# A change to a kernel

A Trainium2 kernel in raw Bass. Each change is traced through the code before it is run; then its result is given, and at the end why.

## The inputs

From the reference program:

~~~python
kernel_name = 'mk_perceiver_d2_seqx_r4_0a54f1'
~~~

The reference program's inputs, by name, type and shape:

~~~text
x: float32 [2, 256, 256]
ctx_1024: float32 [2, 4096, 256]
mask_BxS2_bk1: bool [2, 4096]
L0_xattn_Wq: float32 [256, 256]
L0_xattn_Wk: float32 [256, 256]
L0_xattn_Wv: float32 [256, 256]
L0_xattn_Wo: float32 [256, 256]
L0_attn_W_qkv: float32 [256, 768]
L0_attn_u_qkv: float32 [768]
L0_attn_sigma_qkv: float32 [1]
L0_attn_W_proj: float32 [256, 256]
L0_attn_u_proj: float32 [256]
L0_attn_sigma_proj: float32 [1]
L0_ffn_P_w: float32 [64, 256]
L0_ffn_U1: float32 [12, 64]
L0_ffn_U2: float32 [12, 64]
L0_ffn_U3: float32 [12, 64]
L0_ffn_W1: float32 [12, 256, 256]
L0_ffn_W2: float32 [12, 256, 256]
L0_ffn_b2: float32 [12, 256]
L1_xattn_Wq: float32 [256, 1024]
L1_xattn_bq: float32 [1024]
L1_xattn_Wk: float32 [256, 1024]
L1_xattn_bk: float32 [1024]
L1_xattn_Wv: float32 [256, 1024]
L1_xattn_bv: float32 [1024]
L1_xattn_Wo: float32 [1024, 256]
L1_xattn_bo: float32 [256]
L1_xattn_ln_gamma: float32 [256]
L1_xattn_ln_beta: float32 [256]
L1_attn_Wq: float32 [256, 256]
L1_attn_Wk: float32 [256, 256]
L1_attn_Wv: float32 [256, 256]
L1_attn_Wo: float32 [256, 256]
L1_ffn_w_gate: float32 [768, 256]
L1_ffn_w_up: float32 [768, 256]
L1_ffn_w_down: float32 [256, 768]
~~~

## The kernel

This version passes the check below. Parts that the changes do not touch are left out, as marked.

~~~python
import concourse.bass as bass
from concourse import mybir
from contextlib import ExitStack
F32 = mybir.dt.float32
F16 = mybir.dt.float16
BF16 = mybir.dt.bfloat16
U8 = mybir.dt.uint8
ALU = mybir.AluOpType
ACT = mybir.ActivationFunctionType
AX = mybir.AxisListType
P = 128
B = 2
SQ = 256
NT = B * SQ // P
TOK = B * SQ
D = 256
KT = D // P
SK = 4096
# ... lines 19 to 21 left out
def hold(eng, sem, value, passed):
    eng.wait_ge(sem, value)
    eng.sem_inc(passed, 1)
class Chip:
    def __init__(self, nc, ctx):
        self.nc, self.ctx, self.sems = nc, ctx, []
        self.sem_scope = ctx.enter_context(ExitStack())
        self.s_all = self.psum("s_all", 2048)
        self.s_ps = [self.s_all[:, 0:1024], self.s_all[:, 1024:2048]]
        self.s_banks = [self.s_all[:, i * 512:(i + 1) * 512] for i in range(4)]
        self.a_all, self.o_all = self.psum("a_all", 1024), self.psum("o_all", 1024)
        self.a_ps = [self.a_all[:, 0:512], self.a_all[:, 512:1024]]
        self.o_ps = [self.o_all[:, 0:512], self.o_all[:, 512:1024]]
        self.banks = [self.a_ps[0][:, :], self.a_ps[1][:, :], self.o_ps[0][:, :], self.o_ps[1][:, :],
                      *self.s_banks]
        self.x = self.sb("x", [P, NT, D], F32)
        self.xn = self.sb("xn", [P, NT, D], F32)
        self.xnT = self.sb("xnT", [P, KT, TOK], F32)
        self.ident = self.sb("ident", [P, P], F32)
        self.ones = self.sb("ones", [P, P], F32)
        self.half = self.sb("half", [P, 8], F32)
    def psum(self, name, cols):
        return self.ctx.enter_context(self.nc.psum_tensor(name, [P, cols], F32))
    def sb(self, name, shape, dt, scope=None):
        return (scope or self.ctx).enter_context(self.nc.sbuf_tensor(name, shape, dt))
    def sem(self, name):
        self.sems.append(self.sem_scope.enter_context(self.nc.semaphore(name)))
        return self.sems[-1]
# ... lines 50 to 69 left out
def load_constants(chip, x_dram, query_weight, context):
    nc = chip.nc
    loaded, made = chip.sem("x_loaded"), chip.sem("const_made")
    with nc.Block() as block:
        @block.sync
        def _(sp):
            sp.dma_start(chip.x[:], x_dram.rearrange("(t p) d -> p t d", p=P)).then_inc(loaded, 16)
            query_weight.loads(sp)
            context.first_loads(sp)
            sp.wait_ge(loaded, 16)
        @block.gpsimd
        def _(pool):
            pool.memset(chip.ones[:], 1.0).then_inc(made, 1)
            pool.memset(chip.half[:], -0.5).then_inc(made, 1)
            pool.memset(chip.ident[:], 0.0).then_inc(made, 1)
# ... lines 85 to 91 stand in the diff
        mv = chip.sb(f"{tag}_mv", [P, NT, 2], F32, scope)
        ve = chip.sb(f"{tag}_ve", [P, NT], F32, scope)
        rs = chip.sb(f"{tag}_rs", [P, NT], F32, scope)
        stats, var, rstd, xn_done, tr, tr_out = (
            chip.sem(f"{tag}_{n}") for n in ("stats", "var", "rstd", "xn", "tr", "trout"))
        with nc.Block() as block:
            @block.sync
            def _(sp):
                for p in after:
                    p.loads(sp)
            @block.vector
            def _(dve):
                for t in range(NT):
                    dve.bn_stats(st[:, t, :], chip.x[:, t, :]).then_inc(stats, 1)
                dve.wait_ge(stats, NT)
                for t in range(NT):
                    dve.bn_aggr(mv[:, t, :], st[:, t, :]).then_inc(stats, 1)
                dve.wait_ge(stats, 2 * NT)
                dve.tensor_scalar(ve[:], mv[:, :, 1], 1e-5, None, ALU.add).then_inc(var, 1)
                dve.wait_ge(rstd, 1)
# ... lines 112 to 125 stand in the diff
                        last = pe.transpose(chip.a_ps[k][:, t * P:(t + 1) * P],
                                            chip.xn[:, t, k * P:(k + 1) * P], chip.ident[:])
# ... lines 128 to 133 stand in the diff
    def __init__(self, chip, tag, scope, dram):
        self.src = dram.rearrange("(k p) n -> p k n", p=P)
        self.w = chip.sb(f"{tag}_pw", list(self.src.shape), F32, scope)
        self.loaded = chip.sem(f"{tag}_pld")
    def loads(self, sp):
        sp.dma_start(self.w[:], self.src).then_inc(self.loaded, 16)
    def work(self, pool):
        pass
class Context:
    def __init__(self, chip, scope, ctxT, weights, bias_k):
        self.weights, self.bias_k = weights, bias_k
        self.wf = [chip.sb(f"wf{i}", [P, KT, NH * hd], F32, scope) for i, hd in enumerate((16, 16, 64, 64))]
        self.bk = chip.sb("bk", [P, NH * 64 // P], F32, scope)
        self.cf = [chip.sb(f"cf{j}", [P, KT, CH], F32, scope) for j in range(2)]
        self.ctx_v = ctxT.rearrange("(k p) t -> p k t", p=P)
        self.bk_loaded = chip.sem("bk_loaded")
        self.w_loaded, self.c_loaded = [chip.sem(f"w_loaded{i}") for i in range(4)], [chip.sem(f"c_loaded{j}") for j in range(2)]
# ... lines 151 to 157 left out
def project_context(chip, context, mask, mask_out, scratch, beside):
# ... lines 159 to 173 left out
    with ExitStack() as scope:
# ... lines 175 to 193 left out
        def halves(j, n):
            l, kind, m, s = tiles[n]
            bank = chip.banks[(j * NTILE + n) % NB]
# ... lines 197 to 202 left out
        with nc.Block() as block:
            @block.sync
            def _(sp):
# ... lines 206 to 208 left out
                def step(it, j, last):
                    if not last:
                        hold(sp, c_lo, it * 2 + (j + 1), passed)
                        sp.dma_start(cf[j][:], ctx_v[:, :, bass.ds(it * (2 * CH) + (2 + j) * CH, CH)]).then_inc(c_loaded[j], 16)
                    def split(l, kind):
                        n = max(n for n, tile in enumerate(tiles) if tile[:2] == (l, kind))
                        hold(sp, lo_done, tile_no(it, j, n + 1) + NB, passed)
                    for l in range(2):
                        kd = scratch[l][0].rearrange("h (m p) t -> h p m t", p=P)
                        split(l, "k")
                        for h in range(2):
                            sp.dma_start(kd[h, :, :, bass.ds(it * (2 * CH) + j * CH, CH)], kst[l][h][j][:]).then_inc(stage_free[j], 16)
                        vd = scratch[l][1].rearrange("h p c e -> p h c e")
                        split(l, "v")
                        sp.dma_start(vd[:, :, bass.ds(it * (2 * SUB) + j * SUB, SUB), :], vst[l][j][:]).then_inc(stage_free[j], 16)
                with sp.Fori(0, PAIRS - 1) as it:
                    for j in range(2):
                        step(it, j, False)
# ... lines 227 to 267 left out
            def _(act):
                for i in range(4):
                    act.wait_ge(context.w_loaded[i], 16)
                    act.activation(wh[i][:], wf[i][:], ACT.Copy).then_inc(w_hi, 1)
                    if i == 1:
                        act.wait_ge(c_loaded[0], 16)
                        act.activation(chi[0][:], cf[0][:], ACT.Copy).then_inc(c_hi, 1)
                act.wait_ge(context.bk_loaded, 16)
                def step(it, j, last):
                    act.wait_ge(stage_free[j], it * (OUTS * 16) + 16)
                    for n, (l, kind, m, s) in enumerate(tiles):
                        if n == NTILE // 2 and not last:
                            act.wait_ge(c_loaded[1 - j], it * 16 + 16 * (1 + j))
                            act.activation(chi[1 - j][:], cf[1 - j][:], ACT.Copy).then_inc(c_hi, 1)
                        act.wait_ge(tile_ready, tile_no(it, j, n + 1))
                        src, hi, _lo = halves(j, n)
                        if l == 1 and kind == "k":
                            act.activation(hi, src, ACT.Identity, bias=bk[:, m:m + 1]).then_inc(hi_done, 1)
# ... lines 286 to 293 left out
            def _(dve):
# ... lines 295 to 303 left out
                def step(it, j, last):
                    for n, (l, kind, m, s) in enumerate(tiles):
# ... lines 306 to 309 left out
                        src, hi, lo = halves(j, n)
# ... lines 311 to 320 left out
def project_queries(chip, tag, weight, hd, q_dram):
    nc = chip.nc
    MT = NH * hd // P
    with ExitStack() as scope:
# ... lines 325 to 328 left out
        with nc.Block() as block:
            @block.sync
            def _(sp):
                qd = q_dram.rearrange("h (m p) t -> h p m t", p=P)
# ... lines 333 to 357 left out
class SmallCrossBuffers:
    def __init__(self, chip, tag, scope, q_dram, k_dram, v_dram):
        self.q_dram, self.k_dram, self.v_dram = q_dram, k_dram, v_dram
        self.k = [chip.sb(f"{tag}_k{w}", [P, SK // 2], F16, scope) for w in range(4)]
        self.qa = [chip.sb(f"{tag}_qa{w}", [P, SQ], F16, scope) for w in range(4)]
        self.qb = [chip.sb(f"{tag}_qb{w}", [P, SQ], F16, scope) for w in range(4)]
        self.v = [chip.sb(f"{tag}_v{w}", [P, SK // P, 33], F16, scope) for w in range(4)]
        self.vf = [chip.sb(f"{tag}_vf{w}", [P, SK // P, 32], F32, scope) for w in range(4)]
        self.loaded = [chip.sem(f"{tag}_ld{w}") for w in range(4)]
        self.rows_in = [chip.sem(f"{tag}_rows{w}") for w in range(4)]
    def load_rows(self, eng, w, mask_rows, key_rows, q_rows):
        b, half = w // 2, SK // 2
# ... lines 370 to 374 left out
    def load(self, eng, it, w):
        b, j, half = w // 2, w % 2, SK // 2
# ... lines 377 to 386 left out
def cross_attention_small(chip, tag, buffers, att, mask_rows, key_rows, q_rows, fold, after=()):
# ... lines 388 to 396 left out
    with ExitStack() as scope:
        kbuf, qa, qb, v, vf, loaded, rows_in = (buffers.k, buffers.qa, buffers.qb, buffers.v, buffers.vf,
# ... lines 399 to 403 left out
        ident = chip.sb(f"{tag}_ident", [P, P], F16, scope)
# ... lines 405 to 413 left out
        o_copied, x_ready, x_done, rd_done = (chip.sem(f"{tag}_{n}") for n in ("oc", "xr", "xd", "rdd"))
# ... lines 415 to 471 left out
        with nc.Block() as block:
# ... lines 473 to 487 left out
            def _(pe):
# ... lines 489 to 500 left out
                def chunk(u, place, a, n):
                    w, qt, c, h = a[1], n // 8, n // 2 % 4, n % 2
                    if n == 0:
                        pe.wait_ge(preset[w], PRESETS)
                        pe.wait_ge(rows_in[w], 16 * ROWS)
                        pe.wait_ge(loaded[w], a[0] * (16 * NLOAD) + 16 * NLOAD)
                    r = slice(64 * h, 64 * h + 64)
                    pe.matmul(bank(place)[:], qa[w][r, qt * P:(qt + 1) * P], kbuf[w][r, c * 512:(c + 1) * 512],
                              start=True, stop=True).then_inc(chunk_ready, 1)
# ... lines 510 to 652 left out
class WideCrossBuffers:
    def __init__(self, chip, tag, scope, q_dram, k_dram, v_dram):
        self.q_dram, self.k_dram, self.v_dram = q_dram, k_dram, v_dram
        self.k = [[chip.sb(f"{tag}_k{w}{part}", [P, SK // 2], F16, scope) for part in range(2)] for w in range(4)]
        self.q = [[chip.sb(f"{tag}_q{w}{part}", [P, SQ], F16, scope) for part in range(2)] for w in range(4)]
        self.v = [chip.sb(f"{tag}_v{w}", [P, SK // P, 129], F16, scope) for w in range(4)]
        self.k_loaded = [chip.sem(f"{tag}_kld{w}") for w in range(4)]
        self.q_loaded = [chip.sem(f"{tag}_qld{w}") for w in range(4)]
        self.v_loaded = [chip.sem(f"{tag}_vld{w}") for w in range(4)]
        self.qh = chip.sb(f"{tag}_qh", [P, NH * 64 // P, TOK], F16, scope)
        self.ql = chip.sb(f"{tag}_ql", [P, NH * 64 // P, TOK], F16, scope)
        self.hi, self.lo = chip.sem(f"{tag}_qhd"), chip.sem(f"{tag}_qlod")
        self.first_written, self.written = chip.sem(f"{tag}_qw0"), chip.sem(f"{tag}_qw")
    def loads(self, sp):
        self.load_keys(sp, 0, 0)
    def load_keys(self, eng, it, w):
        b, head, half = w // 2, bass.ds(it * 128 + (w % 2) * 64, 64), SK // 2
        for part in range(2):
# ... lines 671 to 675 left out
        for part in range(2):
# ... lines 677 to 683 left out
def project_queries_wide(chip, tag, weight, bias_q, buffers):
    nc = chip.nc
    MT = NH * 64 // P
    with ExitStack() as scope:
        w, qh, ql = weight.w, buffers.qh, buffers.ql
        bq = chip.sb(f"{tag}_bq", [P, MT], F32, scope)
        loaded, ready, hi, lo = chip.sem(f"{tag}_ld"), chip.sem(f"{tag}_rdy"), buffers.hi, buffers.lo
        with nc.Block() as block:
            @block.sync
            def _(sp):
                sp.dma_start(bq[:], bias_q).then_inc(loaded, 16)
                qd = buffers.q_dram.rearrange("h (m p) t -> h p m t", p=P)
# ... lines 696 to 727 left out
def cross_attention_wide(chip, tag, buffers, att):
# ... lines 729 to 735 left out
    with ExitStack() as scope:
# ... lines 737 to 777 left out
        with nc.Block() as block:
            @block.sync
            def _(sp):
                def turn(a):
                    i = a[1] % 2
                    sp.wait_ge(nm_done, nth(a, 1, 1))
                    for h in range(2):
                        sp.dma_start(qm[i][64 * h:64 * h + 1, :], nm[i][:]).then_inc(qm_turned, 16)
# ... lines 786 to 791 left out
                qd = buffers.q_dram.rearrange("h (m p) t -> h p m t", p=P)
# ... lines 793 to 896 left out
            def _(act):
                def turn(a):
                    i = a[1] % 2
                    act.wait_ge(nm_done, nth(a, 1, 1))
                    for h in range(2):
                        act.dma_start(qm[i][64 * h:64 * h + 1, :], nm[i][:]).then_inc(qm_turned, 16)
                def scaled(a):
# ... lines 904 to 906 left out
                    for t in range(2):
                        act.activation(att[:, 2 * b + t, bass.ds(a[0] * (2 * hd) + (a[1] % 2) * hd, hd)], ov[i][:, t, :], ACT.Copy,
                                       scale=rd[i][:, t:t + 1]).then_inc(att_done, 1)
# ... lines 910 to 978 left out
def rows_project(chip, tag, src, dims, weight, finish, bias_in=None, after=()):
    nc = chip.nc
    K = dims // P
    with ExitStack() as scope:
# ... lines 983 to 985 left out
        bias_ld, tr, tr_out, ready, done = (chip.sem(f"{tag}_{n}") for n in ("bld", "tr", "trout", "rdy", "done"))
# ... lines 987 to 1035 left out
class NormRows:
    def __init__(self, chip, scope, bo, gamma, beta):
        self.chip, self.src = chip, (bo, gamma, beta)
        self.rows = [chip.sb(f"nr_row{i}", [P, D], F32, scope) for i in range(3)]
        self.residual = chip.sb("nr_residual", [P, NT, D], F32, scope)
        self.shifted = chip.sb("nr_shifted", [P, NT, D], F32, scope)
        self.loaded, self.made = chip.sem("nr_ld"), chip.sem("nr_made")
# ... lines 1043 to 1051 left out
def normed_output(chip, tag, acc, rows):
    nc = chip.nc
    with ExitStack() as scope:
        st = chip.sb(f"{tag}_st", [P, NT, 6], F32, scope)
# ... lines 1056 to 1058 left out
        step, var, rstd = (chip.sem(f"{tag}_{n}") for n in ("step", "var", "rstd"))
# ... lines 1060 to 1082 left out
class SpectralScale:
    def __init__(self, chip, tag, scope, w_dram, n, u_dram, sp_dram, out):
        self.chip, self.n, self.out = chip, n, out
        self.w_dram, self.u_dram, self.sp_dram = w_dram, u_dram, sp_dram
        self.w = chip.sb(f"{tag}_w", [P, KT, n], F32, scope)
        self.u = chip.sb(f"{tag}_u", [P, n], F32, scope)
        self.prm = chip.sb(f"{tag}_prm", [P, 1], F32, scope)
        self.wu = chip.sb(f"{tag}_wu", [P, KT, n], F32, scope)
        self.a = chip.sb(f"{tag}_a", [P, KT], F32, scope)
        self.q = chip.sb(f"{tag}_q", [P, 8], F32, scope)
        self.loaded, self.step = chip.sem(f"{tag}_ld"), chip.sem(f"{tag}_step")
# ... lines 1094 to 1097 left out
    def work(self, pool):
        w, u, wu, a, q, n = self.w, self.u, self.wu, self.a, self.q, self.n
        done = 0
        def link(ins):
            nonlocal done
            done += 1
            ins.then_inc(self.step, 1)
            pool.wait_ge(self.step, done)
# ... lines 1106 to 1132 left out
def self_attention(chip, tag, weights, att, beside, scale=None, mask=None, spread=None, scales=None):
# ... lines 1134 to 1139 left out
    with ExitStack() as scope:
# ... lines 1141 to 1144 left out
        ident = chip.sb(f"{tag}_ident", [P, P], F16, scope)
# ... lines 1146 to 1150 left out
        rc = [chip.sb(f"{tag}_rc{i}", [P, 2, 4], F32, scope) for i in range(2)]
# ... lines 1152 to 1166 left out
        with nc.Block() as block:
# ... lines 1168 to 1190 left out
            def _(pe):
# ... lines 1192 to 1235 left out
                def turn():
                    pe.wait_ge(nm_done, NS)
                    pe.wait_ge(lo_done, NQK)
                    for t in range(NT):
                        last = pe.matmul(pbank[2][:, t * P:(t + 1) * P], nm[:, t].rearrange("p j e -> p (j e)"), ident[:],
                                         start=(t == 0), stop=True, skip_group_check=True)
                    last.then_inc(turned, 1)
# ... lines 1243 to 1420 left out
class ExpertWeights:
    def __init__(self, chip, scope, w1T, w2T, pT, uT, b2):
        L, DA = 12, 64
        self.pw = chip.sb("ew_pw", [P, KT, DA], F32, scope)
        self.uw = chip.sb("ew_uw", [DA, 3 * L], F32, scope)
        self.bb = chip.sb("ew_bb", [L, D], F32, scope)
        self.router = ((self.pw[:], pT.rearrange("(k p) n -> p k n", p=P)), (self.uw[:], uT), (self.bb[:], b2))
        self.router_loaded = chip.sem("ew_rld")
        self.src = (w1T, w2T)
        self.ws = [chip.sb(f"ew{i}", [P, KT, 12 * D], F32, scope) for i in range(2)]
        self.hi = [chip.sb(f"ewh{i}", [P, KT, 12 * D], F16, scope) for i in range(2)]
        self.lo = [chip.sb(f"ewl{i}", [P, KT, 12 * D], F16, scope) for i in range(2)]
        self.loaded, self.split = chip.sem("ew_ld"), chip.sem("ew_split")
# ... lines 1434 to 1438 left out
    def pieces(self, i):
        step = 12 * D if i == 0 else 3 * D
# ... lines 1441 to 1443 left out
    def halve(self, pool, i):
        done = self.parts(0) if i else 0
# ... lines 1446 to 1454 left out
def experts(chip, tag, weights):
# ... lines 1456 to 1459 left out
    with ExitStack() as scope:
        pw, uw, bb, ld = weights.pw, weights.uw, weights.bb, weights.router_loaded
# ... lines 1462 to 1481 left out
        with nc.Block() as block:
# ... lines 1483 to 1545 left out
            def _(act):
                for k in range(KT):
                    act.activation(xh[0][:, k, :], chip.xnT[:, k, :], ACT.Copy).then_inc(xh_done, 1)
                act.wait_ge(address_ready, 1)
                act.activation(xa[:], chip.banks[0][0:DA, :], ACT.Copy).then_inc(address_copied, 1)
# ... lines 1551 to 1553 left out
                act.activation(c3T[:], chip.banks[0][0:L, :], ACT.Copy).then_inc(c3_copied, 1)
# ... lines 1555 to 1557 left out
                def hidden_high(t):
                    act.wait_ge(h_turned, t + 1)
                    act.activation(xh[1][:, :, t * P:(t + 1) * P], chip.banks[t][:, 0:D].rearrange("p (k t) -> p k t", k=KT),
                                   ACT.Copy).then_inc(hh_done, 1)
# ... lines 1562 to 1570 left out
            def _(dve):
                dve.memset(gt[:].rearrange("p c i j -> p c (i j)")[:, :, 0:L * L:L + 1], 0.0)
                for k in range(KT):
                    dve.wait_ge(xh_done, k + 1)
                    dve.tensor_tensor(xl[0][:, k, :], chip.xnT[:, k, :], xh[0][:, k, :], ALU.subtract).then_inc(xl_done, 1)
                dve.wait_ge(z_ready, 1)
                dve.tensor_copy(z[:].rearrange("p (r t) l -> p r t l", r=R),
                                chip.banks[1][:, 0:NC3 * L].rearrange("p (t r l) -> p r t l", r=R, l=L)).then_inc(z_done, 1)
                dve.wait_ge(z_done, 1)
                dve.tensor_reduce(mz[:], z[:], AX.X, ALU.max).then_inc(z_done, 1)
                dve.wait_ge(z_done, 2)
                dve.tensor_tensor(ez[:], z[:], mz[:].unsqueeze(2).to_broadcast([P, NC3, L]), ALU.subtract).then_inc(z_done, 1)
# ... lines 1583 to 1591 left out
                def rank(layer):
                    cs = columns(layer)
                    dve.wait_ge(compared, L * (layer + 1))
                    dve.tensor_reduce(rk[:, cs], gt[:, cs], AX.X, ALU.add).then_inc(weighed, 1)
                def weigh(layer):
                    cs, done = columns(layer), 5 * layer
                    n = cs.stop - cs.start
                    dve.wait_ge(weighed, done + 1)
                    dve.wait_ge(exp_done, 1)
                    dve.scalar_tensor_tensor(out=ez[:, cs], in0=rk[:, cs], scalar=2.5, in1=ez[:, cs], op0=ALU.is_lt,
                                             op1=ALU.mult).then_inc(weighed, 1)
                    dve.wait_ge(weighed, done + 2)
                    dve.tensor_reduce(mz[:, cs], ez[:, cs], AX.X, ALU.add).then_inc(weighed, 1)
                    dve.wait_ge(weighed, done + 3)
                    dve.reciprocal(mz[:, cs], mz[:, cs]).then_inc(weighed, 1)
                    dve.wait_ge(weighed, done + 4)
                    dve.tensor_tensor(cz[:, cs], ez[:, cs], mz[:, cs].unsqueeze(2).to_broadcast([P, n, L]), ALU.mult).then_inc(weighed, 1)
                def tile(i, n):
# ... lines 1610 to 1613 left out
                    for h in range(2):
                        src = chip.banks[4 + n % 4][:, h * D:(h + 1) * D]
                        c = cz[:, i * NT + t, 2 * e + h:2 * e + h + 1]
                        if i == 0 and e == 0 and h == 0:
                            dve.tensor_scalar(to, src, c, None, ALU.mult).then_inc(acc, 1)
                        else:
# ... lines 1620 to 1623 left out
                            dve.scalar_tensor_tensor(out=to, in0=src, scalar=c, in1=to, op0=ALU.mult, op1=ALU.add).then_inc(acc, 1)
                def hidden_low(t):
                    dve.wait_ge(hh_done, t + 1)
                    ts = slice(t * P, (t + 1) * P)
                    dve.tensor_tensor(xl[1][:, :, ts], chip.banks[t][:, 0:D].rearrange("p (k t) -> p k t", k=KT),
                                      xh[1][:, :, ts], ALU.subtract).then_inc(hl_done, 1)
# ... lines 1630 to 1634 left out
                for n in range(NTL):
# ... lines 1636 to 1643 left out
                    if n == 17:
                        dve.wait_ge(bias_ready, 1)
                        dve.tensor_tensor(chip.x[:], chip.o_all[:].rearrange("p (t d) -> p t d", t=NT), chip.x[:], ALU.add).then_inc(biased, 1)
# ... lines 1647 to 1651 left out
                    if n < 2:
                        hidden_low(2 + n)
                dve.wait_ge(acc, 4 * NTL)
MAGIC = 12582912.0
class DequantisedWeights:
    def __init__(self, chip, tag, scope, mats, outs):
        self.mats = mats
        F = 1536
        self.NBK = F // 32
# ... lines 1661 to 1667 stand in the diff
            o = rows // P
            wv = self.flat(i)
            for k in range(cols // P):
                for o0 in range(0, o, 4):
                    on = min(4, o - o0)
                    self.jobs.append((i, outs[i][:, k, o0 * P:(o0 + on) * P],
                                      [wv[:, o0 + a, k * P:(k + 1) * P] for a in range(on)]))
    def flat(self, i):
        return self.w[i][:].rearrange("p b e -> p (b e)").rearrange("p (o c) -> p o c", o=self.mats[i].shape[0] // P)
# ... lines 1677 to 1682 stand in the diff
        dve.tensor_reduce(s[:], w[:], AX.X, ALU.max, apply_absolute_value=True).then_inc(self.scaled, 1)
        dve.wait_ge(self.scaled, 3 * i + 1)
        dve.tensor_scalar(s[:], s[:], 1.0 / 7.0, 1e-12, ALU.mult, ALU.max).then_inc(self.scaled, 1)
        dve.wait_ge(self.scaled, 3 * i + 2)
        dve.reciprocal(r[:], s[:]).then_inc(self.scaled, 1)
    def work(self, pool):
        done = 0
        def link(ins):
            nonlocal done
            done += 1
            ins.then_inc(self.step, 1)
            pool.wait_ge(self.step, done)
        NBK = self.NBK
        for i in range(3):
            w, s, r = self.w[i], self.s[i], self.r[i]
            wide = lambda a: a[:].unsqueeze(2).to_broadcast([P, NBK, 32])
            pool.wait_ge(self.scaled, 3 * (i + 1))
            link(pool.tensor_tensor(w[:], w[:], wide(r), ALU.mult))
# ... lines 1701 to 1724 stand in the diff
                n = 0
# ... lines 1726 to 1822 stand in the diff
                for t in range(NT):
                    sp.wait_ge(out, t + 1)
                    sp.dma_start(ov[:, t, :], chip.x[:, t, :]).then_inc(stored, 16)
                sp.wait_ge(stored, 16 * NT)
def perceiver(nc, t, out):
    with ExitStack() as ctx:
        chip = Chip(nc, ctx)
        scratch = [(nc.dram_tensor(f"keys{l}", [2, NH * hd, B * SK], F16).ap(),
                    nc.dram_tensor(f"values{l}", [NH, P, B * SK // P, 1 + 2 * hd], F16).ap())
                   for l, hd in enumerate((16, 64))]
        queries = [nc.dram_tensor(f"queries{l}", [2, NH * hd, TOK], F16).ap() for l, hd in enumerate((16, 64))]
        mask_out = nc.dram_tensor("mask_rows", [B, SK], F16).ap()
        sc = chip.sb("sn", [P, 2], F32)
        with ExitStack() as scope:
            spectral = [SpectralScale(chip, "sq", scope, t["s0w"], 3 * D, t["s0u"], t["s0s"], sc[:, 0:1]),
                        SpectralScale(chip, "sp", scope, t["s0p"], D, t["s0pu"], t["s0ps"], sc[:, 1:2])]
            context = Context(chip, scope, t["ctxT"], [(t["a0k"], t["a0v"]), (t["a1k"], t["a1v"])], t["a1bk"])
            with ExitStack() as inner:
                wq = Prefetch(chip, "q0", inner, t["a0q"])
                load_constants(chip, t["x"], wq, context)
                layer_norm(chip, "ln0")
                project_queries(chip, "q0", wq, 16, queries[0])
            project_context(chip, context, t["mask"], mask_out, scratch, spectral)
        with ExitStack() as block0:
            wo = Prefetch(chip, "o0", block0, t["a0o"])
            weights = [Prefetch(chip, f"s0{n}", block0, t[f"s0{n}"]) for n in "qkv"]
            with ExitStack() as scope:
                att = chip.sb("att0", [P, NT, D], F32, scope)
                with ExitStack() as inner:
                    buffers = SmallCrossBuffers(chip, "x0", inner, queries[0], *scratch[0])
                    cross_attention_small(chip, "x0", buffers, att, mask_out, t["ones2"], t["qrows"], t["fold"], after=[wo, *weights])
                rows_project(chip, "o0", att, D, wo, add_to_x(chip))
            layer_norm(chip, "ln1")
            with ExitStack() as scope:
# ... lines 1857 to 1859 left out
                self_attention(chip, "s0", weights, att, [expert_weights, wo], scale=sc[:, 0:1], mask=t["causal"])
                def finish(dve, n, done):
                    dve.scalar_tensor_tensor(out=chip.x[:, n, :], in0=chip.banks[n][:, 0:D], scalar=sc[:, 1:2],
                                             in1=chip.x[:, n, :], op0=ALU.mult, op1=ALU.add).then_inc(done, 1)
                rows_project(chip, "o1", att, D, wo, finish)
                layer_norm(chip, "ln2")
                experts(chip, "moe", expert_weights)
        chip.recycle_semaphores()
        with ExitStack() as scope:
            acc = chip.sb("acc1", [P, NT, D], F32, scope)
            att = chip.sb("att2", [P, NT, NH * 64], F32, scope)
            with ExitStack() as inner:
                buffers = WideCrossBuffers(chip, "x1", inner, queries[1], *scratch[1])
                with ExitStack() as innermost:
                    wq = Prefetch(chip, "q1", innermost, t["a1q"])
                    layer_norm(chip, "ln3", after=[wq, buffers])
# ... lines 1876 to 1879 left out
            def finish(dve, n, done):
                if n == 0:
                    dve.wait_ge(rows.made, 2)
                dve.tensor_tensor(acc[:, n, :], chip.banks[n][:, 0:D], rows.residual[:, n, :], ALU.add).then_inc(done, 1)
            rows_project(chip, "o2", att, NH * 64, wo, finish, bias_in=t["a1bv"], after=[rows])
            normed_output(chip, "no", acc, rows)
        with ExitStack() as scope:
            weights = [Prefetch(chip, f"s1{n}", scope, t[f"s1{n}"]) for n in "qkv"]
            wo = Prefetch(chip, "o3", scope, t["s1o"])
            upT = chip.sb("upT", [P, KT, 768], F32, scope)
            gateT = chip.sb("gateT", [P, KT, 768], F32, scope)
            downT = chip.sb("downT", [P, 6, D], F32, scope)
            dequantised = DequantisedWeights(chip, "dq", scope, [t["f1u"], t["f1g"], t["f1d"]], [upT, gateT, downT])
            layer_norm(chip, "ln4", after=[*weights, wo])
            with ExitStack() as inner:
# ... lines 1895 to 1902 stand in the diff
    from concourse.bass_utils import run_bass_kernel_spmd
    def a(name):
        return np.asarray(inputs[name])
    def columns(name):
        return a(name).reshape(-1, P).T
    def pad_heads(w):
        out = np.zeros((w.shape[0], NH, 32), w.dtype)
        out[:, :, :16] = w.reshape(w.shape[0], NH, 16)
        return out.reshape(w.shape[0], NH * 32)
    spread = np.zeros((P, P), np.float32)
    for h in range(4):
        spread[32 * h:32 * h + 16, 32 * h + 16] = 1 / 15
# ... lines 1915 to 1919 left out
    host = {
        "x": a("x").reshape(TOK, D), "ctxT": a("ctx_1024").reshape(B * SK, D).T,
# ... lines 1922 to 1935 left out
        "s1o": a("L1_attn_Wo"), "spread": spread,
# ... lines 1937 to 1944 left out
    out = nc.dram_tensor("out_0", (TOK, D), F32, kind="ExternalOutput").ap()
# ... lines 1946 to 1948 left out
~~~

## The check

Each version is built for the chip and then run in the instruction-level simulator with its race detector on. The run must end, and the outputs must be finite and agree with the reference within bounds. A version can fail by a data race, a semaphore race, a deadlock, NaN or inf, wrong values, a read of memory that it has not written, or a refusal by the build. The simulator fills memory that was never written with NaN and refuses most reads of bytes that still belong to an earlier tile.

## Change 1, to the kernel above

~~~diff
--- before.py
+++ after.py
@@ -85,7 +85,7 @@
             pool.wait_ge(made, 3)
             pool.affine_select(out=chip.ident[:], in_=chip.ident[:], compare_op=ALU.not_equal, fill=1.0,
                                base=0, pattern=[[-1, P]], channel_multiplier=1).then_inc(made, 1)
-def layer_norm(chip, tag, after=()):
+def layer_norm(chip, tag, after=(), turned=None, scales=None):
     nc = chip.nc
     with ExitStack() as scope:
         st = chip.sb(f"{tag}_st", [P, NT, 6], F32, scope)
@@ -112,14 +112,22 @@
                 for t in range(NT):
                     dve.tensor_scalar(chip.xn[:, t, :], chip.x[:, t, :], mv[:, t, 0:1], rs[:, t:t + 1],
                                       ALU.subtract, ALU.mult).then_inc(xn_done, 1)
+                if scales is not None:
+                    dve.wait_ge(xn_done, NT)
+                    dve.tensor_reduce(scales.am[:, 0:1], chip.xn[:], AX.XY, ALU.max, apply_absolute_value=True).then_inc(scales.found, 1)
                 dve.wait_ge(tr, 1)
                 dve.tensor_copy(chip.xnT[:, 0, :], chip.a_ps[0][:]).then_inc(var, 1)
             @block.gpsimd
             def _(pool):
                 pool.wait_ge(var, 1)
                 pool.tensor_tensor(rs[:], ve[:], chip.half[:, 0:NT], ALU.pow).then_inc(rstd, 1)
+                if scales is not None:
+                    pool.partition_all_reduce(scales.idle[:], chip.half[:, 0:1], P, bass.bass_isa.ReduceOp.absmax)
+                    scales.over_rows(pool, 0)
             @block.tensor
             def _(pe):
+                if turned is not None:
+                    turned.turn(pe)
                 pe.wait_ge(xn_done, NT)
                 for k in range(KT):
                     for t in range(NT):
@@ -128,6 +136,8 @@
                     last.then_inc(tr, 1)
             @block.scalar
             def _(act):
+                if turned is not None:
+                    turned.keep(act)
                 act.wait_ge(tr, 2)
                 act.activation(chip.xnT[:, 1, :], chip.a_ps[1][:], ACT.Copy).then_inc(tr_out, 1)
 class Prefetch:
@@ -1661,7 +1671,8 @@
         self.w = [chip.sb(f"{tag}_w{i}", [P, self.NBK, 32], F32, scope) for i in range(3)]
         self.s = [chip.sb(f"{tag}_s{i}", [P, self.NBK], F32, scope) for i in range(3)]
         self.r = [chip.sb(f"{tag}_r{i}", [P, self.NBK], F32, scope) for i in range(3)]
-        self.loaded, self.step, self.scaled = (chip.sem(f"{tag}_{n}") for n in ("ld", "step", "scaled"))
+        self.chip = chip
+        self.loaded, self.step, self.scaled, self.tr, self.kept = (chip.sem(f"{tag}_{n}") for n in ("ld", "step", "scaled", "tr", "kept"))
         self.jobs = []
         for i in range(3):
             rows, cols = mats[i].shape
@@ -1677,6 +1688,17 @@
     def loads(self, sp):
         for i in range(3):
             sp.dma_start(self.flat(i), self.mats[i].rearrange("(o p) c -> p o c", p=P)).then_inc(self.loaded, 16)
+    def turn(self, pe):
+        for n, (_i, _dst, srcs) in enumerate(self.jobs):
+            if n >= 4:
+                pe.wait_ge(self.kept, n - 3)
+            for a, src in enumerate(srcs):
+                last = pe.transpose(self.chip.banks[4 + n % 4][:, a * P:(a + 1) * P], src, self.chip.ident[:])
+            last.then_inc(self.tr, 1)
+    def keep(self, act):
+        for n, (_i, dst, srcs) in enumerate(self.jobs):
+            act.wait_ge(self.tr, n + 1)
+            act.activation(dst, self.chip.banks[4 + n % 4][:, 0:len(srcs) * P], ACT.Copy).then_inc(self.kept, 1)
     def scales(self, dve, i):
         w, s, r = self.w[i], self.s[i], self.r[i]
         dve.wait_ge(self.loaded, 48)
@@ -1701,24 +1723,36 @@
             link(pool.tensor_scalar(w[:], w[:], MAGIC, MAGIC, ALU.add, ALU.subtract))
             link(pool.tensor_scalar(w[:], w[:], 7.0, -8.0, ALU.min, ALU.max))
             link(pool.tensor_tensor(w[:], w[:], wide(s), ALU.mult))
-def quantised_ffn(chip, tag, dequantised, upT, gateT, downT, out_dram):
+class FeedForwardScales:
+    def __init__(self, chip, tag, scope):
+        self.am, self.ar, self.sc, self.rc = (chip.sb(f"{tag}_{n}", [P, 5], F32, scope) for n in ("am", "ar", "sc", "rc"))
+        self.idle = chip.sb(f"{tag}_idle", [P, 1], F32, scope)
+        self.found, self.spread = chip.sem(f"{tag}_amd"), chip.sem(f"{tag}_ard")
+    def over_rows(self, pool, i):
+        pool.wait_ge(self.found, i + 1)
+        pool.partition_all_reduce(self.ar[:, i:i + 1], self.am[:, i:i + 1], P, bass.bass_isa.ReduceOp.absmax).then_inc(self.spread, 1)
+def quantised_ffn(chip, tag, scales, upT, gateT, downT, out_dram):
     nc = chip.nc
     I6 = 6
     QM = 32767.0
+    gate_bank = [chip.banks[m] for m in range(I6)]
+    up_bank = [chip.banks[(I6 + m) % 8] for m in range(I6)]
     with ExitStack() as scope:
         xq = chip.sb(f"{tag}_xq", [P, KT, TOK], F32, scope)
         up = chip.sb(f"{tag}_up", [P, I6, TOK], F32, scope)
         gate = chip.sb(f"{tag}_gate", [P, I6, TOK], F32, scope)
         sg = chip.sb(f"{tag}_sg", [P, I6, TOK], F32, scope)
-        am = chip.sb(f"{tag}_am", [P, 5], F32, scope)
-        cm = chip.sb(f"{tag}_cm", [P, 2 * I6], F32, scope)
-        magic = chip.sb(f"{tag}_magic", [P, 1], F32, scope)
-        cmd, magic_set = chip.sem(f"{tag}_cmd"), chip.sem(f"{tag}_magic")
-        ar = chip.sb(f"{tag}_ar", [P, 5], F32, scope)
-        sc = chip.sb(f"{tag}_sc", [P, 5], F32, scope)
-        rc = chip.sb(f"{tag}_rc", [P, 5], F32, scope)
-        st, amd, ard, mm, ev, sgd, dn, out, qd = (chip.sem(f"{tag}_{x}") for x in ("st", "amd", "ard", "mm", "ev", "sgd", "dn", "out", "qd"))
-        stored, tr, tro = chip.sem(f"{tag}_stored"), chip.sem(f"{tag}_tr"), chip.sem(f"{tag}_tro")
+        silu = chip.sb(f"{tag}_silu", [P, I6, TOK], F32, scope)
+        cm = chip.sb(f"{tag}_cm", [P, 4 * I6], F32, scope)
+        magic = chip.sb(f"{tag}_magic", [P, 2], F32, scope)
+        warm = chip.sb(f"{tag}_warm", [P, 1], F32, scope)
+        am, ar, sc, rc, found, spread = scales.am, scales.ar, scales.sc, scales.rc, scales.found, scales.spread
+        linked, magic_set, scale_done = chip.sem(f"{tag}_st"), chip.sem(f"{tag}_magic"), chip.sem(f"{tag}_scd")
+        x_done, gate_ready, up_ready, chunk_max = (chip.sem(f"{tag}_{x}") for x in ("xqd", "gm", "um", "cmd"))
+        gate_round, gate_done, sg_done, sg_round, sg_whole = (chip.sem(f"{tag}_{x}") for x in ("gr", "gq", "sgd", "sgr", "sgw"))
+        up_round, up_done, silu_done, silu_round = (chip.sem(f"{tag}_{x}") for x in ("ur", "uq", "sid", "sir"))
+        down_round, down_done, y_ready, out, stored = (chip.sem(f"{tag}_{x}") for x in ("dr", "dq", "dn", "out", "stored"))
+        product_done = chip.sem(f"{tag}_prd")
         with nc.Block() as block:
             @block.vector
             def _(dve):
@@ -1726,97 +1760,162 @@
                 def link(ins):
                     nonlocal n
                     n += 1
-                    ins.then_inc(st, 1)
-                    dve.wait_ge(st, n)
+                    ins.then_inc(linked, 1)
+                    dve.wait_ge(linked, n)
                 def scale(i, factor=1.0 / QM):
-                    dve.wait_ge(ard, i + 1)
+                    dve.wait_ge(spread, i + 1)
                     link(dve.tensor_scalar(sc[:, i:i + 1], ar[:, i:i + 1], factor, 1e-12, ALU.mult, ALU.max))
                     link(dve.reciprocal(rc[:, i:i + 1], sc[:, i:i + 1]))
-                def rounded(t, src, factor):
-                    link(dve.tensor_scalar(t, src, factor, MAGIC, ALU.mult, ALU.add))
-                    link(dve.tensor_scalar(t, t, MAGIC + QM, MAGIC - QM - 1.0, ALU.min, ALU.max))
-                def qdq(i, t, src):
-                    scale(i)
-                    rounded(t, src, rc[:, i:i + 1])
-                    dve.tensor_scalar(t, t, MAGIC, sc[:, i:i + 1], ALU.subtract, ALU.mult).then_inc(qd, 1)
-                def chunk_maxima(first):
-                    for n in range(first, first + I6):
-                        dve.wait_ge(ev, n + 1)
-                        dve.tensor_reduce(cm[:, n:n + 1], (gate if n < I6 else up)[:, n % I6, :], AX.X, ALU.max, apply_absolute_value=True).then_inc(cmd, 1)
-                    dve.wait_ge(cmd, first + I6)
-                    i = 1 + first // I6
-                    dve.tensor_reduce(am[:, i:i + 1], cm[:, first:first + I6], AX.X, ALU.max).then_inc(amd, 1)
-                dve.memset(magic[:], MAGIC).then_inc(magic_set, 1)
-                dve.tensor_reduce(am[:, 0:1], chip.xnT[:], AX.XY, ALU.max, apply_absolute_value=True).then_inc(amd, 1)
-                qdq(0, xq[:], chip.xnT[:])
-                chunk_maxima(0)
-                qdq(1, gate[:], gate[:])
-                chunk_maxima(I6)
-                qdq(2, up[:], up[:])
-                dve.wait_ge(qd, 3)
-                dve.wait_ge(sgd, 2)
-                link(dve.tensor_scalar(sg[:], sg[:], MAGIC + 65535.0, MAGIC, ALU.min, ALU.max))
-                link(dve.scalar_tensor_tensor(out=gate[:], in0=sg[:], scalar=MAGIC, in1=gate[:], op0=ALU.subtract, op1=ALU.mult))
-                dve.tensor_reduce(am[:, 3:4], gate[:], AX.XY, ALU.max, apply_absolute_value=True).then_inc(amd, 1)
+                def chunk(part, m, src):
+                    c = part * I6 + m
+                    dve.tensor_reduce(cm[:, c:c + 1], src, AX.X, ALU.max, apply_absolute_value=True).then_inc(chunk_max, 1)
+                def largest(i, part, total):
+                    dve.wait_ge(chunk_max, total)
+                    dve.tensor_reduce(am[:, i:i + 1], cm[:, part * I6:(part + 1) * I6], AX.X, ALU.max).then_inc(found, 1)
+                def up_max(m):
+                    dve.wait_ge(up_ready, m + 1)
+                    chunk(1, m, up_bank[m])
+                def gate_back(m):
+                    dve.wait_ge(gate_round, m + 1)
+                    dve.tensor_scalar(gate[:, m, :], gate[:, m, :], MAGIC, sc[:, 1:2], ALU.subtract, ALU.mult).then_inc(gate_done, 1)
+                def silu_max(m):
+                    dve.wait_ge(sg_whole, m + 1)
+                    dve.wait_ge(gate_done, m + 1)
+                    dve.scalar_tensor_tensor(out=silu[:, m, :], in0=sg[:, m, :], scalar=65535.0, in1=gate[:, m, :],
+                                             op0=ALU.min, op1=ALU.mult).then_inc(silu_done, 1)
+                def whole(m):
+                    dve.wait_ge(sg_round, m + 1)
+                    dve.tensor_scalar(sg[:, m, :], sg[:, m, :], MAGIC, None, ALU.subtract).then_inc(sg_whole, 1)
+                def silu_chunk(m):
+                    dve.wait_ge(silu_done, m + 1)
+                    chunk(2, m, silu[:, m, :])
+                def up_back(m):
+                    dve.wait_ge(up_round, m + 1)
+                    dve.tensor_scalar(up[:, m, :], up[:, m, :], MAGIC, sc[:, 2:3], ALU.subtract, ALU.mult).then_inc(up_done, 1)
+                def product(m):
+                    dve.wait_ge(silu_round, m + 1)
+                    dve.wait_ge(up_done, m + 1)
+                    dve.scalar_tensor_tensor(out=gate[:, m, :], in0=silu[:, m, :], scalar=MAGIC, in1=up[:, m, :],
+                                             op0=ALU.subtract, op1=ALU.mult).then_inc(product_done, 1)
+                def product_chunk(m):
+                    dve.wait_ge(product_done, m + 1)
+                    chunk(3, m, gate[:, m, :])
+                dve.memset(magic[:, 0:1], MAGIC).then_inc(magic_set, 1)
+                dve.memset(magic[:, 1:2], -MAGIC).then_inc(magic_set, 1)
+                scale(0)
+                for k in range(KT):
+                    link(dve.tensor_scalar(xq[:, k, :], chip.xnT[:, k, :], rc[:, 0:1], MAGIC, ALU.mult, ALU.add))
+                    dve.tensor_scalar(xq[:, k, :], xq[:, k, :], MAGIC, sc[:, 0:1], ALU.subtract, ALU.mult).then_inc(x_done, 1)
+                for m in range(I6):
+                    dve.wait_ge(gate_ready, m + 1)
+                    chunk(0, m, gate_bank[m])
+                largest(1, 0, I6)
+                scale(1)
+                dve.sem_inc(scale_done, 1)
+                for m in range(I6):
+                    gate_back(m)
+                    if m in (1, 3, 5):
+                        up_max(m // 2)
+                silu_max(0)
+                up_max(3)
+                silu_chunk(0)
+                for m in range(1, 4):
+                    silu_max(m)
+                    if m < 3:
+                        up_max(3 + m)
+                    silu_chunk(m)
+                    if m == 2:
+                        largest(2, 1, 2 * I6 + 3)
+                scale(2)
+                dve.sem_inc(scale_done, 1)
+                for m in range(4, I6):
+                    whole(m)
+                    silu_max(m)
+                    silu_chunk(m)
+                largest(3, 2, 3 * I6)
+                for m in range(4):
+                    up_back(m)
                 scale(3, 2.0 ** -16 / QM)
                 link(dve.tensor_scalar(rc[:, 3:4], rc[:, 3:4], 2.0 ** -16, None, ALU.mult))
-                rounded(gate[:], gate[:], rc[:, 3:4])
-                link(dve.scalar_tensor_tensor(out=gate[:], in0=gate[:], scalar=MAGIC, in1=up[:], op0=ALU.subtract, op1=ALU.mult))
-                dve.tensor_reduce(am[:, 4:5], gate[:], AX.XY, ALU.max, apply_absolute_value=True).then_inc(amd, 1)
-                dve.wait_ge(ard, 5)
+                dve.sem_inc(scale_done, 1)
+                for m in range(4, I6):
+                    up_back(m)
+                product(0)
+                for m in range(1, I6):
+                    product(m)
+                    product_chunk(m - 1)
+                product_chunk(I6 - 1)
+                largest(4, 3, 4 * I6)
+                dve.wait_ge(spread, 5)
                 link(dve.tensor_scalar(ar[:, 4:5], ar[:, 4:5], sc[:, 3:4], None, ALU.mult))
                 scale(4)
                 link(dve.tensor_tensor(rc[:, 4:5], rc[:, 4:5], sc[:, 3:4], ALU.mult))
-                rounded(gate[:], gate[:], rc[:, 4:5])
-                dve.tensor_scalar(gate[:], gate[:], MAGIC, sc[:, 4:5], ALU.subtract, ALU.mult).then_inc(qd, 1)
+                dve.sem_inc(scale_done, 1)
+                dve.tensor_scalar(gate[:, 0, :], gate[:, 0, :], rc[:, 4:5], MAGIC, ALU.mult, ALU.add).then_inc(down_round, 1)
+                for m in range(I6):
+                    dve.wait_ge(down_round, m + 1)
+                    dve.tensor_scalar(gate[:, m, :], gate[:, m, :], MAGIC, sc[:, 4:5], ALU.subtract, ALU.mult).then_inc(down_done, 1)
                 for t in range(NT):
-                    dve.wait_ge(dn, t + 1)
+                    dve.wait_ge(y_ready, t + 1)
                     dve.tensor_tensor(chip.x[:, t, :], chip.banks[t][:, 0:D], chip.x[:, t, :], ALU.add).then_inc(out, 1)
             @block.gpsimd
             def _(pool):
-                for i in range(5):
-                    pool.wait_ge(amd, i + 1)
-                    pool.partition_all_reduce(ar[:, i:i + 1], am[:, i:i + 1], P, bass.bass_isa.ReduceOp.absmax).then_inc(ard, 1)
-            jobs = dequantised.jobs
+                for i in range(1, 5):
+                    scales.over_rows(pool, i)
             @block.tensor
             def _(pe):
-                for n, (_i, _dst, srcs) in enumerate(jobs):
-                    if n >= 4:
-                        pe.wait_ge(tro, n - 3)
-                    for a, src in enumerate(srcs):
-                        last = pe.transpose(chip.banks[4 + n % 4][:, a * P:(a + 1) * P], src, chip.ident[:])
-                    last.then_inc(tr, 1)
-                pe.wait_ge(tro, len(jobs))
-                pe.wait_ge(qd, 1)
-                for n in range(2 * I6):
-                    w = gateT if n < I6 else upT
-                    m = n % I6
-                    if n >= 4:
-                        pe.wait_ge(ev, n - 3)
+                for m in range(I6):
                     for k in range(KT):
-                        last = pe.matmul(chip.banks[n % 4], w[:, k, m * P:(m + 1) * P], xq[:, k, :],
-                                         start=(k == 0), stop=(k == KT - 1))
-                    last.then_inc(mm, 1)
-                pe.wait_ge(ev, 2 * I6)
-                pe.wait_ge(qd, 4)
-                for t in range(NT):
-                    for k in range(I6):
+                        if m == 0:
+                            pe.wait_ge(x_done, k + 1)
+                        last = pe.matmul(gate_bank[m], gateT[:, k, m * P:(m + 1) * P], xq[:, k, :], start=(k == 0), stop=(k == KT - 1))
+                    last.then_inc(gate_ready, 1)
+                for m in range(I6):
+                    if m >= 2:
+                        pe.wait_ge(gate_round, m - 1)
+                    for k in range(KT):
+                        last = pe.matmul(up_bank[m], upT[:, k, m * P:(m + 1) * P], xq[:, k, :], start=(k == 0), stop=(k == KT - 1))
+                    last.then_inc(up_ready, 1)
+                pe.wait_ge(up_round, I6)
+                for k in range(I6):
+                    pe.wait_ge(down_done, k + 1)
+                    for t in range(NT):
                         last = pe.matmul(chip.banks[t][:, 0:D], gate[:, k, t * P:(t + 1) * P], downT[:, k, :],
                                          start=(k == 0), stop=(k == I6 - 1))
-                    last.then_inc(dn, 1)
+                        if k == I6 - 1:
+                            last.then_inc(y_ready, 1)
             @block.scalar
             def _(act):
-                for n, (_i, dst, srcs) in enumerate(jobs):
-                    act.wait_ge(tr, n + 1)
-                    act.activation(dst, chip.banks[4 + n % 4][:, 0:len(srcs) * P], ACT.Copy).then_inc(tro, 1)
-                for n in range(2 * I6):
-                    act.wait_ge(mm, n + 1)
-                    act.activation((gate if n < I6 else up)[:, n % I6, :], chip.banks[n % 4], ACT.Copy).then_inc(ev, 1)
-                act.wait_ge(qd, 2)
-                act.activation(sg[:], gate[:], ACT.Sigmoid).then_inc(sgd, 1)
-                act.wait_ge(sgd, 1)
-                act.wait_ge(magic_set, 1)
-                act.activation(sg[:], sg[:], ACT.Identity, bias=magic[:], scale=65536.0).then_inc(sgd, 1)
+                def rounded(out, src, i, done):
+                    act.activation(out, src, ACT.Identity, bias=magic[:, 0:1], scale=rc[:, i:i + 1]).then_inc(done, 1)
+                def sigmoid(m):
+                    act.wait_ge(gate_done, m + 1)
+                    act.activation(sg[:, m, :], gate[:, m, :], ACT.Sigmoid).then_inc(sg_done, 1)
+                def sigmoid_round(m):
+                    act.wait_ge(sg_done, m + 1)
+                    act.activation(sg[:, m, :], sg[:, m, :], ACT.Identity, bias=magic[:, 0:1], scale=65536.0).then_inc(sg_round, 1)
+                def sigmoid_whole(m):
+                    act.wait_ge(sg_round, m + 1)
+                    act.activation(sg[:, m, :], sg[:, m, :], ACT.Identity, bias=magic[:, 1:2]).then_inc(sg_whole, 1)
+                act.wait_ge(magic_set, 2)
+                act.activation(warm[:], magic[:, 0:1], ACT.Sigmoid)
+                act.wait_ge(scale_done, 1)
+                for m in range(I6):
+                    rounded(gate[:, m, :], gate_bank[m], 1, gate_round)
+                for m in range(I6):
+                    sigmoid(m)
+                    sigmoid_round(m)
+                    if m < 4:
+                        sigmoid_whole(m)
+                act.wait_ge(scale_done, 2)
+                for m in range(I6):
+                    rounded(up[:, m, :], up_bank[m], 2, up_round)
+                act.wait_ge(scale_done, 3)
+                for m in range(I6):
+                    rounded(silu[:, m, :], silu[:, m, :], 3, silu_round)
+                act.wait_ge(scale_done, 4)
+                for m in range(1, I6):
+                    rounded(gate[:, m, :], gate[:, m, :], 4, down_round)
             @block.sync
             def _(sp):
                 ov = out_dram.rearrange("(t p) d -> p t d", p=P)
@@ -1895,8 +1994,9 @@
                 att = chip.sb("att3", [P, NT, D], F32, inner)
                 self_attention(chip, "s1", weights, att, [dequantised], spread=t["spread"], scales=dequantised.scales)
                 rows_project(chip, "o3", att, D, wo, add_to_x(chip))
-            layer_norm(chip, "ln5")
-            quantised_ffn(chip, "f1", dequantised, upT, gateT, downT, out)
+            scales = FeedForwardScales(chip, "f1", scope)
+            layer_norm(chip, "ln5", turned=dequantised, scales=scales)
+            quantised_ffn(chip, "f1", scales, upT, gateT, downT, out)
 def kernel(**inputs):
     import numpy as np
     import concourse.bacc as bacc
~~~

### Trace

1. Hunks in order.
- `layer_norm` signature: gains `turned`, `scales`.
- `layer_norm` body: DVE reduces `chip.xn` into `scales.am[:, 0:1]` (`found`); Pool adds an idle all-reduce and `over_rows(pool, 0)`; PE runs `turned.turn`; ACT runs `turned.keep`.
- `DequantisedWeights`: semaphores `tr`, `kept`; `turn` and `keep` over banks 4 to 7.
- `FeedForwardScales`: `am, ar, sc, rc` of [P, 5], `idle`, `found`, `spread`.
- `quantised_ffn` setup: `gate_bank` 0..5, `up_bank` 6,7,0,1,2,3; new `silu` [P, 6, 512], `cm` [P, 24], `magic` [P, 2], `warm`; about twenty semaphores.
- `quantised_ffn` streams: DVE, Pool, PE and ACT rewritten by chunk.
- `perceiver`: builds `scales` before `ln5`, passes both on.

2. Transposes moved into `ln5`. Job 0 fills bank 4 and increments `tr`; job 4 waits `kept` at 1, which `keep(0)` gives after reading bank 4. A middle job n waits n-3, the read of job n-4. Could PE and ACT wait on each other? ACT runs all of `keep` before `act.wait_ge(tr, 2)`, and PE runs all of `turn` before `pe.wait_ge(xn_done, NT)`; neither list needs the later part. The norm's transposes use `a_ps`, banks 0 and 1, disjoint from 4 to 7. The last four copies have no PE wait, and later matmuls reuse banks 4 and 5. That reuse lies in the next `nc.Block()`. The unchanged norm also leaves its `tr_out` copy unwaited, with readers of `xnT` in the next block, so the block's end must already order such work.

3. First scale. `dve.wait_ge(xn_done, NT)` precedes the reduction of `chip.xn`; its maximum over all rows equals that of `xnT`, a transpose. `found` becomes 1, `over_rows(0)` waits 1, `spread` becomes 1. The Pool idle reduction reads `half`, set at the start, and writes `idle`, which nobody reads. Column 0 of `am` is written before it is read.

4. Counts of `found` and `spread`. `largest(1..4)` bring `found` to 2, 3, 4, 5, matching `found >= i + 1`; `scale(i)` waits `spread >= i + 1`. These agree.

5. Counts of `chunk_max`, all from DVE: six gate chunks, 6. Then up 0,1,2 give 9, up 3 gives 10, silu 0 gives 11, up 4 is 12, silu 1 is 13, up 5 is 14, silu 2 is 15: `largest(2, 1, 2 * I6 + 3)` waits 15. Silu 3,4,5 reach 18, the wait of `largest(3, ...)`; products reach 24. All maxima are present when reduced.

6. PSUM. Up m=0 and 1 use free banks 6 and 7. Up m=2 uses bank 0 after `gate_round >= 1`; m=5 uses bank 3 after 4. DVE's gate reads precede that through `chunk_max` 6, `largest`, `spread`, `scale_done` 1 and ACT. Down matmuls use banks 0..3 after `pe.wait_ge(up_round, I6)`, which follows both readers of every up bank. The four open groups sit in four banks, so the zero-region rule of the Trainium skill's "PSUM — Partial Sum Buffer" is respected. No conflict.

7. Can the DVE and ACT orders deadlock? `gate_back(m)` needs `gate_round`, given after `scale_done` 1. `up_max(2)` needs `up_ready` 3, hence `gate_round` 1. `silu_max(3)` needs `sg_whole` 4, which ACT gives before waiting for `scale_done` 2. `up_back(3)` needs `up_round` 4, given before ACT waits for 3. `scale_done` 4 follows products fed by `silu_round`, issued after 3. Every edge points backward, so no cycle.

8. `sg_whole` has two incrementing engines: ACT for m=0..3 and DVE's `whole` for m=4,5. Can DVE's increment stand in for ACT's? `whole(4)` is issued only after `silu_max(3)` passed `sg_whole >= 4`. DVE's fifth increment therefore follows all four of ACT's, and the wait for 5 needs that fifth. This one is ordered.

9. `down_round` also has two engines. DVE: `dve.sem_inc(scale_done, 1)`, then `dve.tensor_scalar(gate[:, 0, :], ... MAGIC, ALU.mult, ALU.add).then_inc(down_round, 1)`. ACT: `act.wait_ge(scale_done, 4)`, then `for m in range(1, I6): rounded(gate[:, m, :], ..., 4, down_round)`. DVE then waits `down_round >= m + 1` and rewrites chunk m.
At m=0 the wait is for 1. Does only DVE's chunk 0 raise it? `scale_done` 4 is raised before chunk 0 is even issued, and nothing makes ACT wait for it. ACT's chunk 1 can provide the 1, so the wait has two possible suppliers. It is the only wait standing between DVE's write of `gate[:, 0, :]` and the in-place read.
At m=1 the value 2 may be DVE plus ACT 1 or ACT 1 plus ACT 2; chunk 1 is finished in both. A middle m=3 needs 4, so at least three ACT increments. Last m=5 needs 6, all of them. Only m=0 is unsafe in data, though several waits have ambiguous suppliers.

10. Does DVE queue order rescue m=0? "VectorE: DVE Perf Modes" in the Trainium skill warns that the drain between DVE operations does not make a same-engine read-after-write safe without a semaphore. The code agrees: `link` waits after each dependent operation. With ACT's increment first, the second operation can read chunk 0 before it has landed. A shorter DVE operation probably finishes first in a typical run, but no edge enforces it.

11. Remaining places. `scale` ends in `link`, so each `sem_inc(scale_done)` follows completed `sc` and `rc`; other columns are disjoint. `product(m)` overwrites `gate` after `silu_round` and the earlier `silu_done` waits, so the sigmoid and silu reads have ended. `magic` is covered by `magic_set >= 2`. Bias and scale operands are [P, 1] SBUF, legal for ACT. The dropped clamps bound values already scaled by the absolute maximum; the sigmoid keeps its upper minimum of 65535. Pool touches no PSUM. `silu` adds 12 KiB beside roughly 100 KiB; no space fault appears.

12. Weighing: banks, counts and deadlock edges close, as does `sg_whole`. `down_round` remains: two unordered engines raise it, and its first wait takes either increment. Values would likely be right on a typical schedule, so the failure would come from the race detector. The shared counter is the root, with the chunk 0 data race its consequence; a semaphore race is forecast.

Verdict before the run: it fails with a semaphore race (chance of passing: 10 in 100).

### Result

The version failed with a semaphore race.

~~~text
SemaphoreRace: DVE (I-19897) waits for semaphore $135 f1_dr >= 1, which can be met by Activation (I-20047) (incremented it to 1) and also by DVE (I-19895) (incremented it to 6): on hardware the wait may pass after either.
~~~

## Trying a fix

Step 9 found it. `$135 f1_dr` is `down_round`: DVE I-19897 waits for 1, which Activation I-20047 supplied, while DVE I-19895, chunk 0's rounding, brought 6. Chunk 0 needs DVE's own `linked` counter; `down_round` must count only ACT's five chunks.

~~~diff
--- before.py
+++ after.py
@@ -1852,7 +1852,8 @@
                 link(dve.tensor_tensor(rc[:, 4:5], rc[:, 4:5], sc[:, 3:4], ALU.mult))
                 dve.sem_inc(scale_done, 1)
-                dve.tensor_scalar(gate[:, 0, :], gate[:, 0, :], rc[:, 4:5], MAGIC, ALU.mult, ALU.add).then_inc(down_round, 1)
+                link(dve.tensor_scalar(gate[:, 0, :], gate[:, 0, :], rc[:, 4:5], MAGIC, ALU.mult, ALU.add))
                 for m in range(I6):
-                    dve.wait_ge(down_round, m + 1)
+                    if m > 0:
+                        dve.wait_ge(down_round, m)
                     dve.tensor_scalar(gate[:, m, :], gate[:, m, :], MAGIC, sc[:, 4:5], ALU.subtract, ALU.mult).then_inc(down_done, 1)
                 for t in range(NT):
~~~

`link` waits for chunk 0's own increment of `linked`, which DVE alone raises. ACT rounds chunks 1 to 5, so `down_round >= m` is met by exactly the increment of chunk m and ends at 5. `sg_whole` needs no change, since each DVE increment follows the preceding wait. No space or semaphore is added. The remaining risk is a data race or a numerical deviation that the first stop hid. Chance of passing: 88 in 100.

The patched version passed the check.

The run confirms that the patched version passes, though it was not run on a chip. The patch cures the fault: chunk 0's read now waits for its own write, and `down_round` counts ACT alone. It gives up nothing of the change, since a wait already stood there and ACT still rounds chunks 1 to 5 beside DVE. The printed code shows no other place to mend.

## Why change 1 failed

The deciding rule is the message's: a wait that different, unordered increments can meet fails. Before the change, `rounded` put each DVE rounding of `gate` through `link`, whose counter DVE alone raised, so the in-place read always waited for its own write.

On a chip the result could be wrong: the wait may pass on ACT's chunk 1 while DVE's write of chunk 0 is in flight.

The trace in hindsight. The forecast was right, and step 9 decided it; its counts for the later waits hold too. Step 10's "A shorter DVE operation probably finishes first in a typical run" is not borne out by the run shown: DVE's increment brought the count to 6, after all five of ACT's. Step 2 inferred the ordering at the block's end from unchanged code, and the passing run is consistent with it. The patched version leaves the `sg_whole` sharing of step 8 as it was and passes: each DVE increment there is ordered after the wait that it could have disturbed.

To carry over. When a change splits a chunk loop between two engines, list every engine that increments each semaphore and check, for each wait, that every increment it is not meant to count is ordered after the wait or after the increments that it counts.
